# A change to a kernel

A Trainium2 kernel in Tile for eight cores. Each change is traced through the code before it is run; then its result is given, and at the end why.

## The inputs

From the reference program:

~~~python
kernel_name = 'mk_conv_preact_d1_conv_nchw256_54c41c'
~~~

The reference program's inputs, by name, type and shape, before any split over the cores:

~~~text
x: bfloat16 [64, 256, 28, 28]
L0_conv_M: bfloat16 [256, 256, 3, 3]
L0_conv_Z: bfloat16 [8, 256, 256, 3, 3]
L0_conv_alpha: bfloat16 [256, 1, 1]
L0_conv_rv: bfloat16 [1, 8]
~~~

## The kernel

This version passes the check below.

~~~python
import ml_dtypes
import numpy as np
from concourse import mybir
from concourse.libnrt import PhysicalAddress, logical_to_physical_core_id
from concourse.replica_groups import get_dma_mask_from_physical
CORES = ("core_a", "core_b", "hbm")
BF = mybir.dt.bfloat16
F32 = mybir.dt.float32
F16 = mybir.dt.float16
ALU = mybir.AluOpType
ACT = mybir.ActivationFunctionType
AX = mybir.AxisListType
GROUPS = [list(range(8))]
SLOTS = 12
GROUP, LAG = 6, 3
ROUNDS = 32
CREDITS = -(-(ROUNDS - SLOTS) // GROUP)
Q = 392
NI = 8
HW = 784
T = 14
W = 28
ORDER = (0, 3, 1, 2)
def input_shard_spec():
    return {
        "x": (CORES, None, None, None),
        "L0_conv_M": (CORES, None, None, None),
        "L0_conv_Z": (None, CORES, None, None, None),
    }
def _tables():
    p = np.arange(96)[:, None]
    c = np.zeros((96, 41), np.float32)
    c[:, 0:32] = p % 32 == np.arange(32)
    c[:, 32:40] = p // 32 == np.arange(8) % 3
    c[64:96, 40] = 1.0
    p = np.arange(128)[:, None]
    g = np.where(p // 8 == np.arange(128) // 8, -1.0, 0.0)
    return c, g.astype(ml_dtypes.bfloat16)
def kernel(tc, ins, outs):
    nc = tc.nc
    x, M, Z = ins["x"], ins["L0_conv_M"], ins["L0_conv_Z"]
    alpha, rv = ins["L0_conv_alpha"], ins["L0_conv_rv"]
    out = outs[0]
    tab_d, neg_d = (nc.inline_tensor(t, name=f"table{k}") for k, t in enumerate(_tables()))
    from contextlib import ExitStack
    with ExitStack() as st:
        const = st.enter_context(tc.sbuf_pool(name="const", bufs=1))
        upool = st.enter_context(tc.sbuf_pool(name="u", bufs=3))
        rpool = st.enter_context(tc.sbuf_pool(name="r", bufs=2))
        tmp = st.enter_context(tc.sbuf_pool(name="tmp", bufs=2))
        opool = st.enter_context(tc.sbuf_pool(name="o", bufs=3))
        psum = st.enter_context(tc.psum_pool(name="ps", bufs=4))
        zt = [const.tile([96, 3, 1152], BF, name=f"zt{ic}") for ic in range(2)]
        xt = [const.tile([128, 2, HW], BF, name=f"x{i}") for i in range(NI)]
        tab = const.tile([96, 41], F32, name="tab")
        neg32 = const.tile([128, 128], F32, name="neg32")
        neg = const.tile([128, 128], BF, name="neg")
        rvb = const.tile([96, 8], BF, name="rvb")
        pk = const.tile([96, 9], F32, name="pk")
        coef = const.tile([96, 3], F32, name="coef")
        rsel = const.tile([96, 3, 32], BF, name="rsel")
        al_b = const.tile([128, 2], BF, name="al_b")
        al = const.tile([128, 2], F32, name="al")
        nal = const.tile([128, 2], F32, name="nal")
        zero = const.tile([128, 512], BF, name="zero")
        gate = const.tile([1, 2], BF, name="gate")
        sg0 = const.tile([128, 1], BF, name="sg0")
        PAIRS = ((0, 3), (1, 2))
        g1 = [const.tile([128, 32, 3], BF, name=f"g1_{ic}") for ic in range(2)]
        gsum = [const.tile([128, 32, 3], BF, name=f"gsum{ic}") for ic in range(2)]
        wmine = [[const.tile([128, 32, 6], BF, name=f"wm{ic}{k}") for k in range(2)] for ic in range(2)]
        wall = [[const.tile([128, 256, 6], BF, name=f"wall{ic}{k}") for k in range(2)] for ic in range(2)]
        slots = [const.tile([128, 7, Q], BF, name=f"slot{k}")
                 for k in range(SLOTS)]
        zf = Z.rearrange("k o i a b -> (k o) (i a b)")
        mf = M.rearrange("o i a b -> o (i a b)")
        def load_x(eng, i):
            eng.dma_start(xt[i][:], x[i].rearrange("(h p) a b -> p h (a b)", p=128))
        st.enter_context(tc.manual_schedule())
        nc.vector.memset(zero[:], 0.0)
        nc.scalar.dma_start(tab[:], tab_d[:])
        for ic in range(2):
            cols = slice(ic * 1152, ic * 1152 + 1152)
            nc.sync.dma_start(zt[ic][:, 0:2, :], zf[0:192, cols].rearrange("(g p) f -> p g f", p=96))
            if ic == 0:
                nc.sync.dma_start(rvb[:], rv[0:1, :].to_broadcast([96, 8]))
            nc.sync.dma_start(zt[ic][0:64, 2, :], zf[192:256, cols])
            nc.sync.dma_start(zt[ic][64:96, 2, :], mf[:, cols])
        nc.sync.dma_start(neg[:], neg_d[:])
        for ic in range(2):
            nc.sync.dma_start(xt[0][:, ic, :], x[0, 128 * ic:128 * ic + 128].rearrange("p a b -> p (a b)"))
        load_x(nc.sync, 1)
        with nc.allow_non_contiguous_dma(reason="two values per partition"):
            nc.sync.dma_start(al_b[:], alpha.rearrange("(h p) a b -> p (h a b)", p=128))
        cc = st.enter_context(tc.collective(
            replica_groups=GROUPS, shared_outs=[w[:] for half in wall for w in half] + [s[:] for s in slots],
            sems=4 + SLOTS + CREDITS))
        nc.scalar.activation(sg0[:], zero[:, 0:1], ACT.Sign)
        warm = psum.tile([128, 512], F32, name="warm", tag="A")
        def keep_warm(n):
            for _ in range(n):
                nc.tensor.matmul(warm[:], zero[:, 0:128], zero[:], start=True, stop=True)
        keep_warm(8)
        nc.vector.tensor_copy(pk[:, 8:9], tab[:, 40:41])
        nc.vector.tensor_tensor(pk[:, 0:8], rvb[:], tab[:, 32:40], op=ALU.mult)
        nc.vector.tensor_reduce(coef[:], pk[:].rearrange("p (g b) -> p g b", b=3), axis=AX.X, op=ALU.add)
        nc.vector.tensor_tensor(rsel[:], tab[:, 0:32].unsqueeze(1).to_broadcast([96, 3, 32]),
                                coef[:].unsqueeze(2).to_broadcast([96, 3, 32]), op=ALU.mult)
        nc.gpsimd.tensor_copy(neg32[:], neg[:])
        def weight_banks():
            return {ky: psum.tile([128, 512], F32, name=f"wps{ky}", tag="B") for ky in (0, 2, 1)}
        def weight_sums(ic, wps, groups):
            for g in groups:
                for ky in (0, 2, 1):
                    for kx in range(3):
                        nc.tensor.matmul(
                            wps[ky][:, kx * 32:kx * 32 + 32],
                            zt[ic][:, g, 3 * ky + kx::9],
                            rsel[:, g, :],
                            start=(g == 0 and kx == 0), stop=(g == 2 and kx == 2), skip_group_check=True,
                        )
        def weight_signs(ic, wps):
            for ky, dst in ((0, wmine[ic][0][:, :, 0:3]), (2, wmine[ic][0][:, :, 3:6]), (1, g1[ic][:])):
                nc.scalar.activation(
                    dst.rearrange("p j k -> p k j"),
                    wps[ky][:, 0:96].rearrange("p (k j) -> p k j", j=32), ACT.Sign)
        def weight_transform(ic):
            (m0, m1) = (w[:] for w in wmine[ic])
            nc.vector.tensor_tensor(gsum[ic][:], m0[:, :, 0:3], m0[:, :, 3:6], op=ALU.add)
            nc.vector.tensor_tensor(gsum[ic][:], gsum[ic][:], g1[ic][:], op=ALU.add)
            nc.vector.tensor_scalar(m1[:, :, 0:3], gsum[ic][:], 0.5, None, op0=ALU.mult)
            nc.vector.tensor_tensor(m1[:, :, 3:6], m1[:, :, 0:3], g1[ic][:], op=ALU.subtract)
        def gather(ic, k):
            sem = cc.sems[2 * ic + k]
            inc = cc.remote_dma_broadcast_einops(
                wall[ic][k][:].rearrange("p (r j) c -> p r (j c)", r=8),
                wmine[ic][k][:].rearrange("p j c -> p (j c)"),
                remote_sem=sem, repeat="R p f -> S p R f")
            cc.wait_inc(sem, inc, acquire=[wall[ic][k][:]])
        def sums_on_pe(i, ic):
            mps = psum.tile([128, 112], F32, name="mps", tag="A")
            for c in range(7):
                nc.tensor.matmul(mps[:], neg[:], xt[i][:, ic, c * 112:c * 112 + 112],
                                 start=(c == 0), stop=(c == 6))
            return mps
        def reduced(nsum, ic, mps):
            nc.vector.tensor_reduce(nsum[:, ic:ic + 1], mps[:], axis=AX.X, op=ALU.add)
        def sums_on_act(i, ic, part):
            junk = rpool.tile([128, HW], BF, name="junk", tag="junk")
            nc.scalar.activation(junk[:], xt[i][:, ic, :], ACT.Copy, accum_out=part[:, ic:ic + 1])
        def signs(i, r, nsum, ic, rows=slice(0, 28)):
            px = slice(W * rows.start, W * rows.stop)
            nc.scalar.activation(r[:, ic, px], xt[i][:, ic, px], ACT.Sign,
                                 bias=nsum[:, ic:ic + 1], scale=float(8 * HW))
        def new_r():
            return rpool.tile([128, 2, HW], BF, name="r")
        def new_u():
            return upool.tile([128, 2, 4, T, W], BF, name="u")
        def transform(r, u, pos, c=slice(0, 2), t0=0, t1=T):
            rr = r[:].rearrange("p c (t e w) -> p c t e w", t=T, e=2)
            ev, od = rr[:, c, :, 0, :], rr[:, c, :, 1, :]
            if pos == 0:
                a = max(t0, 1)
                nc.vector.tensor_tensor(u[:, c, 0, a:t1], od[:, :, a - 1:t1 - 1], od[:, :, a:t1], op=ALU.subtract)
                if t0 == 0:
                    nc.vector.tensor_scalar(u[:, c, 0, 0], od[:, :, 0], -1.0, None, op0=ALU.mult)
            elif pos == 3:
                b = min(t1, T - 1)
                nc.vector.tensor_tensor(u[:, c, 3, t0:b], ev[:, :, t0 + 1:b + 1], ev[:, :, t0:b], op=ALU.subtract)
                if t1 == T:
                    nc.vector.tensor_scalar(u[:, c, 3, T - 1], ev[:, :, T - 1], -1.0, None, op0=ALU.mult)
            else:
                nc.vector.tensor_tensor(u[:, c, pos, t0:t1], od[:, :, t0:t1], ev[:, :, t0:t1],
                                        op=ALU.add if pos == 1 else ALU.subtract)
        spans = {1: (slice(0, W), slice(0, W)), 0: (slice(1, W), slice(0, W - 1)),
                 2: (slice(0, W - 1), slice(1, W))}
        def banks(own=False):
            p1, p0 = psum.tile([128, 2, 256], F32, name="p1", tag="A"), psum.tile([128, 2, 256], F32, name="p0", tag="B")
            if not own:
                return p0, p1, p1, p0
            p2, p3 = psum.tile([128, 2, 256], F32, name="p2", tag="A"), psum.tile([128, 2, 256], F32, name="p3", tag="B")
            return p0, p1, p2, p3
        def matmuls(step, u, acc, pos, ic, start, stop):
            i, oh, t0, m = step
            pair, k = next((p, p.index(pos)) for p in PAIRS if pos in p)
            out_rows = acc[pos][:, k, 0:m * W].rearrange("p (t w) -> p t w", t=m)
            for n, kx in enumerate((1, 0, 2)):
                so, si = spans[kx]
                nc.tensor.matmul(
                    out_rows[:, :, so],
                    wall[ic][pair == (1, 2)][:, 128 * oh:128 * oh + 128, 3 * k + kx],
                    u[:, ic, pos, t0:t0 + m, si],
                    start=start and n == 0, stop=stop and n == 2, skip_group_check=True,
                )
        def conv(step, u, acc, part=None):
            for pos in (1, 2, 0, 3):
                if part is not None and pos == 3:
                    nc.tensor.matmul(acc[0][:, 0, 200:200 + part.shape[1]], neg32[:], part[:], start=True, stop=True)
                for ic in range(2):
                    matmuls(step, u, acc, pos, ic, ic == 0, ic == 1)
        def output(step, acc, order, batch=()):
            i, oh, t0, m = step
            pa, pb = acc[1], acc[0]
            f = m * W
            ot = opool.tile([128, Q], BF, name="ot")
            x_px = xt[i][:, oh, 2 * W * t0:2 * W * t0 + 2 * f]
            x_rows = x_px.rearrange("p (t e w) -> p e t w", t=m, e=2)
            ot_rows = ot[:, 0:2 * f].rearrange("p (t e w) -> p e t w", t=m, e=2)
            t2 = tmp.tile([128, 7, 2, W], F32, name="t2")
            def add(o, pos, scale, rest):
                p = acc[pos][:, pos in (2, 3), 0:f].rearrange("p (t w) -> p t w", t=m)
                nc.vector.scalar_tensor_tensor(o, p, scale[:, oh:oh + 1], rest, op0=ALU.mult, op1=ALU.add)
            if order is not None:
                terms = [(pos, k, nal if (pos, k) == (2, 1) else al) for pos in order
                         for k in {0: (0,), 3: (1,)}.get(pos, (0, 1))]
                rest = [x_rows[:, 0], x_rows[:, 1]]
                left = [3, 3]
                for pos, k, scale in terms:
                    left[k] -= 1
                    o = t2[:, 0:m, k] if left[k] else ot_rows[:, k]
                    add(o, pos, scale, rest[k])
                    rest[k] = o
                return ot
            c12 = tmp.tile([128, 2, 196], F16, name="c12")
            nc.scalar.copy(c12[:, :, 0:f], pa[:, :, 0:f])
            if batch:
                nsum = const.tile([128, 2 * len(batch)], F32, name=f"nsum{batch[0]}")
                nc.scalar.copy(nsum[:], pb[:, 0, 200:200 + 2 * len(batch)])
                for k, j in enumerate(batch):
                    nsums[j] = nsum[:, 2 * k:2 * k + 2]
            sd = tmp.tile([128, 2, 196], F16, name="sd")
            nc.vector.tensor_tensor(sd[:, 0, 0:f], c12[:, 0, 0:f], c12[:, 1, 0:f], op=ALU.add)
            nc.vector.tensor_tensor(sd[:, 1, 0:f], c12[:, 0, 0:f], c12[:, 1, 0:f], op=ALU.subtract)
            sd_rows = sd[:, :, 0:f].rearrange("p e (t w) -> p e t w", t=m)
            pb_rows = pb[:, :, 0:f].rearrange("p e (t w) -> p e t w", t=m)
            nc.vector.tensor_tensor(t2[:, 0:m].rearrange("p t e w -> p e t w"), pb_rows, sd_rows, op=ALU.add)
            nc.vector.scalar_tensor_tensor(
                ot[:, 0:2 * f], t2[:, 0:m].rearrange("p t e w -> p (t e w)"), al[:, oh:oh + 1],
                x_px, op0=ALU.mult, op1=ALU.add)
            return ot
        o5 = out.rearrange("(r i) (h p) a b -> i h p r (a b)", r=8, p=128)
        credits, rounds = [], []
        def deliver(step, ot):
            i, oh, t0, m = step
            n = len(rounds)
            rounds.append(None)
            slot = slots[n % SLOTS]
            f = 2 * W * m
            px = slice(2 * W * t0, 2 * W * t0 + f)
            g, first = divmod(n - SLOTS, GROUP)
            if g >= 0 and first == 0:
                cc.wait_inc(cc.sems[4 + SLOTS + g], credits[g], block_collective=True)
            for arm in tc.SwitchCoreId([mybir.EngineType.Pool, mybir.EngineType.SP], n=256):
                rank = arm.logical % 8
                root = arm.logical - rank
                def phys(r):
                    return logical_to_physical_core_id(root + r, arm.node_id_4, trn_type="TRN2")
                mask = [get_dma_mask_from_physical(phys(r), phys(0)) for r in range(8)]
                if rank:
                    dpa = PhysicalAddress.from_phys(phys(0), node_id=arm.node_id_4)
                    cc.remote_dma(slot[:, rank - 1, 0:f], ot[:, 0:f], remote_sem=cc.sems[4 + n % SLOTS],
                                  pid=dpa.pnc, routing_id=dpa.rid, dma_engine_mask=mask[rank])
                    if 0 < n < 4:
                        nc.sync.dma_start(gate[:], ot[0:1, 0:2])
                        load_x(nc.sync, 4 + n)
                else:
                    if n == 0:
                        for k in range(5, NI):
                            load_x(nc.sync, k)
                    nc.sync.dma_start(o5[i, oh, :, 0, px], ot[:, 0:f])
                    cc.wait_inc(cc.sems[4 + n % SLOTS], sum(bin(m).count("1") for m in mask[1:]), acquire=[slot[:]])
                    nc.sync.dma_start(o5[i, oh, :, 1:8, px], slot[:, :, 0:f])
            g, left = divmod(n - LAG - GROUP + 1, GROUP)
            if left == 0 and 0 <= g < CREDITS:
                free = [slots[k % SLOTS][:] for k in range(GROUP * g, GROUP * g + GROUP)]
                credit = cc.remote_sem_update_broadcast(cc.sems[4 + SLOTS + g], release=free)
                credits.append(credit.ins.remote_sem_inc())
        steps = [(i, oh, t0, 7) for i in range(NI) for t0 in (0, 7) for oh in range(2)]
        acc, rs, us, parts, nsums = {}, {}, {}, {}, {}
        def start(s):
            acc[s] = banks(i_of(s) == NI - 1)
            conv(steps[s], us[steps[s][0]], acc[s], parts.get(s))
        i_of = lambda s: steps[s][0]
        def finish(s):
            deliver(steps[s], output(steps[s], acc[s], (0, 3, 1, 2) if s < 2 else (1, 2, 0, 3) if i_of(s) == NI - 1 else None,
                                    next((b for b in total_at if total_at[b] == s), ())))
        before, behind = {}, {}
        total_at = {}
        def at(table, s, *what):
            table.setdefault(s, []).append(what)
        batches = {(2,): (3, 1), (3,): (6, 3), (4, 5): (10, 6), (6, 7): (18, 14)}
        batch_of = {}
        for batch, (total, first) in batches.items():
            total_at[batch] = total
            for k, j in enumerate(batch):
                batch_of[j] = batch
                for ic in range(2):
                    at(before, first + 2 * k + ic, "sum", j, ic)
                    at(behind, max(4 * j - 8, total) + ic, "sign", j, ic)
                for k4, pos in enumerate((1, 2, 0, 3)):
                    at(behind, 4 + (k4 + 1) // 2 if j == 2 else 4 * j - 5 + k4, "u", j, pos)
        sums = {}
        def prepare(what, j, k):
            if what == "sum":
                batch = batch_of[j]
                if (j, k) == (batch[0], 0):
                    sums[batch] = tmp.tile([128, 2 * len(batch)], F32, name="part")
                    parts[total_at[batch]] = sums[batch]
                sums_on_act(j, k, sums[batch][:, 2 * batch.index(j):])
            elif what == "sign":
                if k == 0:
                    rs[j] = new_r()
                signs(j, rs[j], nsums[j], k)
            else:
                if j not in us:
                    us[j] = new_u()
                transform(rs[j], us[j], k)
        rs[0], us[0], rs[1], us[1] = new_r(), new_u(), new_r(), new_u()
        n0, n1 = (const.tile([128, 2], F32, name=f"n{i}") for i in range(2))
        wps = weight_banks()
        weight_sums(0, wps, range(3))
        weight_signs(0, wps)
        gather(0, 0)
        weight_transform(0)
        gather(0, 1)
        wps = weight_banks()
        weight_sums(1, wps, range(2))
        m0 = []
        for ic in range(2):
            keep_warm(1)
            m0.append(sums_on_pe(0, ic))
        weight_sums(1, wps, (2,))
        for ic in range(2):
            reduced(n0, ic, m0[ic])
            signs(0, rs[0], n0, ic, slice(0, 16))
        weight_signs(1, wps)
        gather(1, 0)
        for ic in range(2):
            for pos in ORDER:
                transform(rs[0], us[0], pos, slice(ic, ic + 1), 0, 7)
            if ic == 0:
                weight_transform(1)
                gather(1, 1)
        m1 = [sums_on_pe(1, ic) for ic in range(2)]
        for ic in range(2):
            signs(0, rs[0], n0, ic, slice(16, 28))
        nc.sync.dma_start(gate[:], wmine[1][1][0:1, 0, 4:6])
        for i in (2, 3, 4):
            load_x(nc.sync, i)
        acc[0], acc[1] = banks(), banks()
        for ic in range(2):
            for pair in PAIRS:
                for s in range(2):
                    for pos in pair:
                        matmuls(steps[s], us[0], acc[s], pos, ic, ic == 0 and pos == pair[0], ic == 1 and pos == pair[1])
        for ic in range(2):
            reduced(n1, ic, m1[ic])
            signs(1, rs[1], n1, ic)
        for s in range(len(steps)):
            for one in before.get(s, ()):
                prepare(*one)
            if s == 0:
                for pos in ORDER:
                    transform(rs[0], us[0], pos, t0=7)
                nc.vector.tensor_copy(al[:], al_b[:])
                nc.vector.tensor_scalar(nal[:], al_b[:], -1.0, None, op0=ALU.mult)
            if 1 < s + 1 < len(steps):
                start(s + 1)
            finish(s)
            if s in (0, 1):
                for pos in (1, 2) if s == 0 else (0, 3):
                    transform(rs[1], us[1], pos)
            for one in behind.get(s, ()):
                prepare(*one)
~~~

## The check

Each version is built for the chip and then run in the instruction-level simulator with its race detector on. The run must end, and the outputs must be finite and agree with the reference within bounds. A version can fail by a data race, a semaphore race, a deadlock, NaN or inf, wrong values, a read of memory that it has not written, or a refusal by the build. The simulator fills memory that was never written with NaN and refuses most reads of bytes that still belong to an earlier tile. Tile gives a tile its slot at its first write; tiles of one tag take their slots in the order in which the code first writes them, while other ready work may be reordered; a deadlock over slots is found when the kernel is built.

## Change 1, to the kernel above

~~~diff
--- before.py
+++ after.py
@@ -156,7 +156,7 @@
             return rpool.tile([128, 2, HW], BF, name="r")
         def new_u():
             return upool.tile([128, 2, 4, T, W], BF, name="u")
-        def transform(r, u, pos, c=slice(0, 2), t0=0, t1=T):
+        def transform(r, u, pos, c=slice(0, 2), t0=0, t1=T, eng=nc.vector):
             rr = r[:].rearrange("p c (t e w) -> p c t e w", t=T, e=2)
             ev, od = rr[:, c, :, 0, :], rr[:, c, :, 1, :]
             if pos == 0:
@@ -170,7 +170,7 @@
                 if t1 == T:
                     nc.vector.tensor_scalar(u[:, c, 3, T - 1], ev[:, :, T - 1], -1.0, None, op0=ALU.mult)
             else:
-                nc.vector.tensor_tensor(u[:, c, pos, t0:t1], od[:, :, t0:t1], ev[:, :, t0:t1],
+                eng.tensor_tensor(u[:, c, pos, t0:t1], od[:, :, t0:t1], ev[:, :, t0:t1],
                                         op=ALU.add if pos == 1 else ALU.subtract)
         spans = {1: (slice(0, W), slice(0, W)), 0: (slice(1, W), slice(0, W - 1)),
                  2: (slice(0, W - 1), slice(1, W))}
@@ -282,23 +282,23 @@
             conv(steps[s], us[steps[s][0]], acc[s], parts.get(s))
         i_of = lambda s: steps[s][0]
         def finish(s):
-            deliver(steps[s], output(steps[s], acc[s], (0, 3, 1, 2) if s < 2 else (1, 2, 0, 3) if i_of(s) == NI - 1 else None,
+            deliver(steps[s], output(steps[s], acc[s], (0, 3, 1, 2) if s == 0 else (1, 2, 0, 3) if i_of(s) == NI - 1 else None,
                                     next((b for b in total_at if total_at[b] == s), ())))
         before, behind = {}, {}
         total_at = {}
         def at(table, s, *what):
             table.setdefault(s, []).append(what)
-        batches = {(2,): (3, 1), (3,): (6, 3), (4, 5): (10, 6), (6, 7): (18, 14)}
+        batches = {(2, 3): (4, (1, 2, 3, 4)), (4, 5, 6, 7): (10, (5, 6, 7, 7, 8, 8, 9, 9))}
         batch_of = {}
-        for batch, (total, first) in batches.items():
+        for batch, (total, when) in batches.items():
             total_at[batch] = total
             for k, j in enumerate(batch):
                 batch_of[j] = batch
                 for ic in range(2):
-                    at(before, first + 2 * k + ic, "sum", j, ic)
-                    at(behind, max(4 * j - 8, total) + ic, "sign", j, ic)
+                    at(before, when[2 * k + ic], "sum", j, ic)
+                    at(behind, (total if k == 0 else max(4 * j - 8, total + 2)) + ic, "sign", j, ic)
                 for k4, pos in enumerate((1, 2, 0, 3)):
-                    at(behind, 4 + (k4 + 1) // 2 if j == 2 else 4 * j - 5 + k4, "u", j, pos)
+                    at(behind, 5 + k4 // 2 if j == 2 else max(4 * j - 5 + k4, total + 2 + k4 // 2), "u", j, pos)
         sums = {}
         def prepare(what, j, k):
             if what == "sum":
@@ -366,9 +366,11 @@
                 nc.vector.tensor_scalar(nal[:], al_b[:], -1.0, None, op0=ALU.mult)
             if 1 < s + 1 < len(steps):
                 start(s + 1)
+            if s == 0:
+                transform(rs[1], us[1], 1, eng=nc.gpsimd)
             finish(s)
             if s in (0, 1):
-                for pos in (1, 2) if s == 0 else (0, 3):
+                for pos in (2,) if s == 0 else (0, 3):
                     transform(rs[1], us[1], pos)
             for one in behind.get(s, ()):
                 prepare(*one)
~~~

### Trace

1. The hunks, in order.
 - `transform` gains `eng=nc.vector`.
 - Its last branch (pos 1 and 2) issues on `eng`.
 - `finish` gives step 1 `order=None`, so that step takes the Scalar-copy path: tags `c12`, `sd`, `t2`, PSUM tags A and B.
 - `batches` becomes two groups with explicit sum times, which touches `part`, PSUM columns from 200, `nsum` widths, and the times of "sign" and "u".
 - Step 0 issues `transform(rs[1], us[1], 1, eng=nc.gpsimd)` before `finish(0)`, and the later loop there keeps only pos 2.

2. The GpSimd transform. With pos 1 it runs `eng.tensor_tensor(u[:, c, pos, t0:t1], od..., ev..., op=ALU.add)`. All three operands are bf16 tiles in SBUF; none is in PSUM, which the Trainium skill's PSUM page closes to GpSimd. The operands `rs[1]` were written by `signs(1, rs[1], n1, ic)` for both halves before the main loop. `us[1]` is a distinct tile and its pos 1 plane is first read by `start(4)`, issued at s = 3. The writer is a Tile-tracked access, so that read waits on it. Positions 2, 0 and 3 still come from Vector at s = 0 and s = 1, so all four planes have a writer.

3. Does the GpSimd instruction race with its neighbour on the same engine? The only other compute on it shown is `nc.gpsimd.tensor_copy(neg32[:], neg[:])`, on unrelated bytes. Pool also carries remote DMA work in `SwitchCoreId`, which does not read `us[1]`. Nothing here fails.

4. Step 1 with `order=None`. `acc[1]` is from `banks()`, so `acc[1][1]` is p1 and holds pos 1 at k = 0 and pos 2 at k = 1; p0 holds pos 0 and pos 3. The short path forms c12 = (m1, m2), the sum and difference, adds p0's planes, then scales by `al` and adds x. The ordered path gives even = m0+m1+m2 and odd = m1−m2+m3, the latter through `nal` for (2, 1). These agree. `al` is written at s = 0. `batch` is () at s = 1, since the totals are 4 and 10, so no nsum copy is made. Intermediates in F16 follow the same path as later steps.

5. Widths. The batch of four passes `part` of shape [128, 8]; the matmul writes columns 200 to 207 of a 256-column plane, while conv outputs use 0 to 195. The `nsum` copy reads exactly that span. Tag `part` has two slots and only two tiles are made, so neither reuses the other. The list `when` has 4 and 8 entries, and indices 2k+ic reach 3 and 7, so there is no indexing fault.

6. Signs and u times. For j = 2, signs fall behind s = 4 and 5; u at 5, 5, 6, 6. In `behind[5]` the sign was appended before the u entries. For j = 3, signs are at 6 and 7, u at 7, 8, 9, 10. For j = 4, signs are at 10 and 11, u at 12, 12, 13, 14, and `start(16)` is issued at s = 15. For j = 7, signs are at 20 and 21, u at 23 to 26, before `start(28)` at s = 27. Tag `r` has two slots: r4 first written at 10 replaces r2, whose last reader is at 6; r5 at 12 replaces r3, whose last reader is at 10. No slot cycle arises.

7. Sum times against the matmul that totals them. The question is whether every column of `part` is written before it is read. The main loop runs `for one in before.get(s, ())` first, then `start(s + 1)`, which calls `conv(..., parts.get(s))` with the new step number. So the total for step 10 is issued in trip s = 9, after `before[9]`. Batch (4, 5, 6, 7) has sums at 5, 6, 7, 7, 8, 8, 9, 9, the last in `before[9]`. That batch is complete in time.

8. Batch (2, 3) has total 4 and times (1, 2, 3, 4). Trip 1 allocates the [128, 4] tile, sets `parts[4]`, and writes column 0 for (2, 0). Trip 2 writes column 1 for (2, 1). Trip 3 writes column 2 for (3, 0), and then `start(4)` is called in that same trip. Its conv issues `nc.tensor.matmul(acc[0][:, 0, 200:204], neg32[:], part[:], ...)`, reading columns 0 to 3. Column 3, for (3, 1), is written by `sums_on_act` in `before[4]`, in trip 4, after that read in code order.

9. Could any earlier write supply column 3? `accum_out=part[:, ic:ic + 1]` receives the slice starting at 2·index(j), so (3, 1) alone addresses column 3. No memset of `part` exists. It is the first tile of tag `part` in `tmp`, so no earlier part tile filled the slot. Tile's tracking puts the trip-4 write behind the read as a later write; it does not move it ahead. The old table had (2,) with sums at 1 and 2 and total 3, issued in trip 2, and (3,) with sums at 3 and 4 and total 6, issued in trip 5. Both were complete, so the old placement does not excuse this one.

10. Consequence of the read. Never-written bytes are NaN in the simulator, so column 203 of the PSUM plane would become NaN if the read itself is let through. The copy at `finish(4)` would put it in `nsums[3]` column 1, which is the bias for image 3's second-half signs, and from there it would spread to u and the outputs.

11. Weighing. The early read is fixed by the code order on every core and schedule. The other changes close: the GpSimd add is legal and tracked, step 1's algebra agrees, and slots rotate cleanly. The first fault met is the step-4 total matmul taking in a column of `part` nothing has written. The forecast is a failure as a read of unwritten memory, with NaN as its visible consequence if the read itself is let through.

Verdict before the run: it reads memory that it has not written, or goes out of bounds (chance of passing: 3 in 100).

### Result

The version read memory that it had not written, or went out of bounds.

~~~text
concourse.bass_interp.WorkerFailure: Worker process crashed during simulation: 1 (exit code 1), 2 (exit code 1), 3 (exit code 1), 4 (exit code 1), 5 (exit code 1), 6 (exit code 1), 7 (exit code 1), 8 (exit code 1)
Worker 1 raised RuntimeError: Attempt to read data for sbuf tensor part_825 (id: 61) accessed memory that's partially uninitialized
(The other workers' errors are in this exception's `raised`, and on stderr.)
~~~

## Trying a fix

Step 8 found it: `part_825` (id 61), partially uninitialized on all 8 workers, is the [128, 4] tile of batch (2, 3). Column 3 is scheduled for trip 4, but `start(4)` reads it in trip 3. The fourth entry of `when` must therefore be at most 3.

~~~diff
--- before.py
+++ after.py
@@ -289,5 +289,5 @@
         def at(table, s, *what):
             table.setdefault(s, []).append(what)
-        batches = {(2, 3): (4, (1, 2, 3, 4)), (4, 5, 6, 7): (10, (5, 6, 7, 7, 8, 8, 9, 9))}
+        batches = {(2, 3): (4, (1, 2, 3, 3)), (4, 5, 6, 7): (10, (5, 6, 7, 7, 8, 8, 9, 9))}
         batch_of = {}
         for batch, (total, when) in batches.items():
~~~

Both sums of image 3 now precede `start(4)` in trip 3, so all four columns are written before the total matmul; the batch of four already ends in trip 9, before `start(10)`. Image 3 is loaded before the main loop, the two `junk` slots just rotate, and no tile is added. What remains is a fault the early stop hid, in the Pool add or in the later rotation of `r` and `u`; their recounted times look sound. Chance of passing: 90 in 100.

The patched version passed the check.

The pass confirms that the total for step 4 now follows all four sums; the patched version was not run on a chip. The patch cures the fault and gives up only the one-per-trip spread: `before[3]` holds both sums of image 3. "On all 8 workers" goes too far: only worker 1's error is printed. "Must" holds for total 4; a total of 5 would also need image 2's first two "u" entries and image 3's first one moved, since each would come before the second sign of its image.

## Why change 1 failed

The deciding rule, that never-written memory may as a rule not be read, comes from the check; Tile keeps a later write behind an earlier read and so cannot supply the column. That the reader is the total matmul is inferred from the code. A chip would be harmed too, by the code itself (not run): the bias of image 3's second-half signs would be formed from whatever column 3 held.

The trace in hindsight. Steps 7 and 8 decided it: step 7 placed `start(s + 1)` after `before[s]`, and step 8 applied that order to the batch (2, 3).

Step 6's slot count holds when recounted: tag `r` has two slots and allocations run r0, r1, r2, r3, r4, r5, so r4 takes r2's slot, last read at 6, and r5 takes r3's, last read at 10.

The patched version keeps the GpSimd add, step 1's short path and the new sign and u times, and its pass in the simulator found no fault in them together; no run tested one of them alone.

To carry over. When sums are moved between trips of a schedule, check that each column's writing trip is no later than the trip that issues the total, and that a write in that same trip comes ahead of the total; here `start(s + 1)` puts that one trip before the step the table names.
